# A change to a kernel

A Trainium2 kernel in raw Bass. Each change is traced through the code before it is run; then its result is given, and at the end why.

## The inputs

From the reference program:

~~~python
kernel_name = 'mk_xattn_seq_d2_seqx_r4_96f1b7'
~~~

The reference program's inputs, by name, type and shape:

~~~text
x: float32 [8, 256, 256]
ctx_1024: float32 [8, 256, 256]
L0_xattn_mmha_wq: float32 [256, 256]
L0_xattn_mmha_wq_b: float32 [256]
L0_xattn_mmha_wk: float32 [256, 256]
L0_xattn_mmha_wk_b: float32 [256]
L0_xattn_mmha_wv: float32 [256, 256]
L0_xattn_mmha_wv_b: float32 [256]
L0_xattn_mmha_wo: float32 [256, 256]
L0_xattn_mmha_wo_b: float32 [256]
L0_xattn_mha_wq: float32 [256, 256]
L0_xattn_mha_wq_b: float32 [256]
L0_xattn_mha_wk: float32 [256, 256]
L0_xattn_mha_wk_b: float32 [256]
L0_xattn_mha_wv: float32 [256, 256]
L0_xattn_mha_wv_b: float32 [256]
L0_xattn_mha_wo: float32 [256, 256]
L0_xattn_mha_wo_b: float32 [256]
L0_xattn_ln1_g: float32 [256]
L0_xattn_ln1_b: float32 [256]
L0_xattn_ln2_g: float32 [256]
L0_xattn_ln2_b: float32 [256]
L0_xattn_ln3_g: float32 [256]
L0_xattn_ln3_b: float32 [256]
L0_xattn_ffn_w1: float32 [256, 1024]
L0_xattn_ffn_b1: float32 [1024]
L0_xattn_ffn_w2: float32 [1024, 256]
L0_xattn_ffn_b2: float32 [256]
L1_xattn_sa_wq: float32 [256, 256]
L1_xattn_sa_bq: float32 [256]
L1_xattn_sa_wk: float32 [256, 256]
L1_xattn_sa_bk: float32 [256]
L1_xattn_sa_wv: float32 [256, 256]
L1_xattn_sa_bv: float32 [256]
L1_xattn_sa_wo: float32 [256, 256]
L1_xattn_sa_bo: float32 [256]
L1_xattn_ca_wq: float32 [256, 256]
L1_xattn_ca_bq: float32 [256]
L1_xattn_ca_wk: float32 [256, 256]
L1_xattn_ca_bk: float32 [256]
L1_xattn_ca_wv: float32 [256, 256]
L1_xattn_ca_bv: float32 [256]
L1_xattn_ca_wo: float32 [256, 256]
L1_xattn_ca_bo: float32 [256]
L1_xattn_ln1_g: float32 [256]
L1_xattn_ln1_b: float32 [256]
L1_xattn_ln2_g: float32 [256]
L1_xattn_ln2_b: float32 [256]
L1_xattn_ln3_g: float32 [256]
L1_xattn_ln3_b: float32 [256]
L1_xattn_router_w: float32 [256, 8]
L1_xattn_router_b: float32 [8]
L1_xattn_e_w1: float32 [8, 256, 1024]
L1_xattn_e_b1: float32 [8, 1024]
L1_xattn_e_w2: float32 [8, 1024, 256]
L1_xattn_e_b2: float32 [8, 256]
~~~

## The kernel

This version passes the check below. Parts that the changes do not touch are left out, as marked.

~~~python
from contextlib import ExitStack
import numpy as np
import concourse.bass as bass
from concourse import mybir
F32 = mybir.dt.float32
F32R = mybir.dt.float32r
BF16 = mybir.dt.bfloat16
U32 = mybir.dt.uint32
I32 = mybir.dt.int32
ALU = mybir.AluOpType
ACT = mybir.ActivationFunctionType
AX_X = mybir.AxisListType.X
P = 128
B, S, D = 8, 256, 256
H, DK = 16, 16
FF, E = 1024, 8
TILES = S // P
KC = D // P
FC = FF // P
HPC = H // KC
CALLS = 4
NCALL = CALLS * B
ALL_TILES = B * TILES
EPS = 1e-5
SCALE = DK ** -0.5
MASKED = -1e30
GROUP = 256
GT = GROUP // P
TOP = 2
REGION = 2 * B * S
EXPERT_TILES = REGION // GROUP
SLOT_TILES = (TOP * B * S + E * (GROUP - 1)) // GROUP
assert SLOT_TILES % 2 == 1
PAIRS = SLOT_TILES // 2
PLACES = SLOT_TILES + 2
X_TILES = E * EXPERT_TILES + 1
MORE = SLOT_TILES - E
TOKEN, EXPERT, SHARE = D, D + 1, D + 2
ROW = D + 3
SCATTERS = 16 * TOP * TILES
FILLED = 16 * E
FFN, FINAL = "ffn", "final"
PARTS = 3
Q_PART_OF_ROWS = (0, 0, 0, 1, 1, 2)
K_PART_OF_ROWS = (0, 1, 2, 0, 1, 0)
PRODUCT_ROWS = len(Q_PART_OF_ROWS) * DK
SHIFT_PARTS = 2
SCORE_ROWS = PRODUCT_ROWS + SHIFT_PARTS
CAUSAL = (True, False, True, False)
PRE, POST = (0, 1, FFN), (3, FINAL)
HALF = H // 2
CONTEXTS = 3
WORK_BANKS = 3
SLOT = 16
WARM = 40
WARM_HEAD, WARM_TURN, WARM_OUT_T, WARM_WO, WARM_FINAL_T, WARM_ROUTER, WARM_RANK, WARM_EXPERTS = 2, 5, 11, 7, 34, 5, 12, 75
LAG = {"scalar": {"T": 0.1, "q": 1.4, "k": 1.7, "v": 2.0, "out_T": 0.1, "up": 1.4, "head": 0.6, "shift": 0.5, "final_T": 0.5, "out": 1.4, "scale": 2.4},
       "vector": {"max": 0.6, "q": 2.2, "k": 1.9, "shift": 2.8, "wo": 1.6, "down": 0.4, "turn": 0.7, "ln": 0, "apply": 3.6, "router": 0.6, "rank": 1.0},
       "gpsimd": {"mask": 0.6, "bias": 0.2, "ln": 0, "gain": 3.3, "q": 3.7, "k": 2.9, "scatter": 0},
       "sync": {"q": 5.2, "k": 5.8, "shift": 0.5, "store": 0.2, "fetch": 0.3, "context": 0.1}}
AT = {"shares": (68.5, 71.5, 74.0, 77.0), "fill": 79.0, "ln": -7.4, "T": -1.9, "q": 0.4, "k": -0.9, "v": 6.4, "bias": 11.7, "context": 8.3, "max": 14.8, "shift": 28.3, "head": 32.8, "weigh0": 43.7,
      "weigh1": 50.0, "turn": 52.5, "out_T": 55.0, "wo": 56.5, "ffn_ln": 59.5, "ffn_T": 62.7, "ffn_bias": 67.4, "up": (68.0, 73.3, 75.1, 76.7),
      "down": (79.0, 81.5), "final_ln": 59.3, "final_T": 64.7, "store": 63.1, "router": 65.5, "rank": 67.7, "scatter": 85.5, "post_ln": -15.3}
PACE = {"max": 0.77, "head": 1.06}
def by_three(lane, stage):
    return stage in POST and lane < B - 1
def plan_norm(at, lane, stage):
    return [(at, kind, lane, stage) for kind in (("ln", "scale", "gain") if by_three(lane, stage) else ("ln", "apply"))]
def plan_call(n):
    c, lane = divmod(n, B)
    steps = [(AT[kind], kind, lane, c) for kind in ("T", "q", "k", "v", "bias", "shift", "turn", "out_T", "wo")]
    if c != 2:
        steps += plan_norm(AT["post_ln" if c in POST else "ln"], lane, c)
    if not CAUSAL[c] and c // 2 * B + lane + CONTEXTS < 2 * B:
        steps += [(AT["context"], "context", lane, c)]
    for kind in ("max", "head", "mask") if CAUSAL[c] else ("max", "head"):
        pass_of = "max" if kind == "max" else "head"
        steps += [(AT[pass_of] + PACE[pass_of] * h, kind, lane, (c, h)) for h in range(H)]
    for half in range(2):
        steps += [(AT[f"weigh{half}"], kind, lane, (c, half)) for kind in ("weigh", "out")]
    if c == 1:
        steps += plan_norm(AT["ffn_ln"], lane, FFN) + [(AT["ffn_T"], "T", lane, FFN), (AT["ffn_bias"], "bias", lane, FFN)]
        steps += [(at, kind, lane, j) for kind in ("up", "down") for j, at in enumerate(AT[kind])]
    elif c == CALLS - 1:
        steps += plan_norm(AT["final_ln"], lane, FINAL) + [(AT[kind], kind, lane, FINAL) for kind in ("final_T", "store", "router", "rank", "scatter")]
        steps += [(at, "share", lane, i) for i, at in enumerate(AT["shares"])]
        if lane in (B - 3, B - 2):
            steps += [(AT["fill"], "fill", lane, FINAL)]
    return [(n * SLOT + at, kind, lane, arg) for at, kind, lane, arg in steps]
def plan_fetches():
    steps = [(1.5, "fetch", 0, "rows")]
    steps += [(SLOT * (lane - 3) + 3.0, "fetch", lane, "x") for lane in range(3, B)]
    steps += [(SLOT * 3 + 2.0, "fetch", 0, ("w", 1)), (SLOT * 4 + 2.0, "fetch", 0, "ffn"), (SLOT * 6 + 2.0, "fetch", 0, "contexts"), (SLOT * 7 + 2.0, "fetch", 0, "router")]
    steps += [(SLOT * 11 + 12.0, "fetch", 0, ("w", 2)), (SLOT * 19 + 12.0, "fetch", 0, ("w", 3)), (SLOT * 23 + 2.0, "fetch", 0, "expert")]
    return steps
STEPS = sorted([step for n in range(NCALL) for step in plan_call(n)] + plan_fetches(), key=lambda step: step[0])
def count_steps():
    place, total = {}, {}
    for _, kind, lane, arg in STEPS:
        place[kind, lane, arg] = total.get(kind, 0)
        total[kind] = total.get(kind, 0) + 1
    return place, total
PLACE, TOTAL = count_steps()
USES = {"T": 1, "q": 1, "k": 1, "v": 1, "shift": 1, "turn": 2, "out_T": 1, "wo": 1, "up": 1, "down": 1, "final_T": 1, "router": 1, "rank": 1}
def count_work():
    uses, n = {}, 0
    for _, kind, lane, arg in STEPS:
        for j in range(USES.get(kind, 0)):
            uses[kind, lane, arg, j] = (n, n % WORK_BANKS, n // WORK_BANKS)
            n += 1
    return uses
WORK = count_work()
def build(nc, t, out):
    with ExitStack() as ctx:
        def sb(name, shape, dt=F32):
            return ctx.enter_context(nc.sbuf_tensor(name, shape, dt))
        x_rows = nc.dram_tensor("x_rows", [P * ALL_TILES + 2 * GROUP, D], F32).ap()
        slots_x = nc.dram_tensor("slots_x", [X_TILES * GROUP, ROW], F32).ap()
# ... lines 119 to 128 left out
def attention_part(nc, t, x_rows, slots_x, ident, minus_half, eps, w1, w2, b1_expert, tile_expert, tile_source):
    with ExitStack() as ctx:
        def sb(name, shape, dt=F32):
            return ctx.enter_context(nc.sbuf_tensor(name, shape, dt))
        def ring(n, name, shape, dt=F32):
            return [sb(f"{name}{i}", shape, dt) for i in range(n)]
        def psum(name):
            return ctx.enter_context(nc.psum_tensor(name, [P, 512], F32))
        def sem(name):
            return ctx.enter_context(nc.semaphore(name))
# ... lines 139 to 142 left out
        at = 0
        def of_columns(n):
            nonlocal at
            at += n
            return columns[:, at - n:at]
# ... lines 148 to 150 left out
        def of_row(i):
            return row[:, i * D:(i + 1) * D]
# ... lines 153 to 162 left out
        q_stack = ring(3, "q_stack", [P, H, S], BF16)
        k_stack = ring(3, "k_stack", [P, H, S], BF16)
        v = ring(3, "v", [P, TILES, H, 2 * DK])
        h = ring(2, "h", [P, TILES, D])
        hT = ring(2, "hT", [P, KC, S])
        h_of = {FFN: sb("h_ffn", [P, TILES, D])}
        hT_of = dict.fromkeys((FFN, FINAL), sb("hT_ffn_final", [P, KC, S]))
        u = ring(2, "u", [P, H // 4, S])
        q_part = [sb(f"q_part{i}", [P, KC, S], BF16) for i in range(PARTS)]
        k_part = [sb(f"k_part{i}", [P, KC, S], BF16) for i in range(PARTS)]
        q_rest, k_rest = (sb(n, [P, KC, S]) for n in ("q_rest", "k_rest"))
        iota_e = sb("router_iota", [P, E])
        before = sb("before", [P, P], BF16)
# ... lines 176 to 202 left out
        neg_max = sb("neg_max", [P, TILES, H])
        neg_max_T = [sb(f"neg_max_T{i}", [H, S], BF16) for i in range(SHIFT_PARTS)]
        probs = ring(H, "probs", [P, TILES * S])
        inv_sum = sb("inv_sum", [P, TILES, H])
        o = sb("o", [P, TILES, D])
        oT = sb("oT", [P, KC, S])
        hidden = sb("hidden", [P, FC, S])
        uses = ("main", FFN, FINAL)
        stats, mean_var, var_eps, rstd, offset = ({k: sb(f"{name}_{k}", [P, TILES] + more) for k in uses} for name, more in (("stats", [6]), ("mean_var", [2]), ("var_eps", []), ("rstd", []), ("offset", [])))
        def use(stage):
            return stage if stage in uses else "main"
        work = [psum(f"work{i}") for i in range(WORK_BANKS)]
        s1 = [psum(f"s1_{i}") for i in range(2)]
        s2 = [psum(f"s2_{i}") for i in range(2)]
        pv = psum("pv")
        consts = sem("consts")
        loaded_qk = [sem(f"loaded_qk{c}") for c in range(CALLS)]
        loaded_vo = [sem(f"loaded_vo{c}") for c in range(CALLS)]
        loaded_ffn = sem("loaded_ffn")
        loaded_columns = sem("loaded_columns")
        loaded_row = sem("loaded_row")
        loaded_router = sem("loaded_router")
        x_in = [sem(f"x_in{i}") for i in range(B)]
        context_in = [sem(f"context_in{i}") for i in range(CONTEXTS)]
        work_full = sem("work_full")
        work_free = [sem(f"work_free{i}") for i in range(WORK_BANKS)]
        var_ready = sem("var_ready")
        rstd_ready = sem("rstd_ready")
# ... lines 231 to 233 left out
        hT_ready = sem("hT_ready")
        q_part_ready = [sem(f"q_part{i}_ready") for i in range(PARTS)]
        k_part_ready = [sem(f"k_part{i}_ready") for i in range(PARTS)]
        q_rest_ready = sem("q_rest_ready")
        k_rest_ready = sem("k_rest_ready")
        maxima_ready = sem("maxima_ready")
        v_ready = sem("v_ready")
        q_stacked = [sem(f"q_stacked{i}") for i in range(3)]
        k_stacked = [sem(f"k_stacked{i}") for i in range(3)]
        shift_T_ready = [sem(f"shift_T{i}_ready") for i in range(SHIFT_PARTS)]
# ... lines 244 to 269 left out
        def nth(kind, lane, arg):
            return PLACE[kind, lane, arg] + 1
        def filled(kind, lane, arg, j=0):
            return WORK[kind, lane, arg, j][0] + 1
        def bank(kind, lane, arg, j=0):
            return work[WORK[kind, lane, arg, j][1]]
        def freed(kind, lane, arg, j=0):
            return work_free[WORK[kind, lane, arg, j][1]]
        def wait_past(engine, semaphore, count):
            if count > 0:
                engine.wait_ge(semaphore, count)
        def run(step, lag):
            own = [(when + lag.get(kind, 0), kind, lane, arg) for when, kind, lane, arg in STEPS if kind in step]
            for _, kind, lane, arg in sorted(own, key=lambda one: one[0]):
                step[kind](lane, arg)
        def wait_norm(engine, lane, stage):
            if by_three(lane, stage):
                engine.wait_ge(gained, nth("gain", lane, stage))
            else:
                engine.wait_ge(h_ready, nth("apply", lane, stage))
        def exps_done(n, hd):
            return n * H + hd + 1
        STACKED = 16 * len(Q_PART_OF_ROWS)
        block = ctx.enter_context(nc.Block())
        @block.sync
        def _(sp):
            def load_x(lane):
                sp.dma_start(x[lane], t["x"][lane]).then_inc(x_in[lane], 16)
            def load_qk(c):
                sp.dma_start(w_qk[c % 2][:], t["w_qk"][c]).then_inc(loaded_qk[c], 16)
            def load_vo(c):
                sp.dma_start(w_vo[c % 2][:], t["w_vo"][c]).then_inc(loaded_vo[c], 16)
            def load_context(m):
                sp.dma_start(cT[m % CONTEXTS][:], t["context"][m % B]).then_inc(context_in[m % CONTEXTS], 16)
# ... lines 304 to 308 left out
            def fetch(lane, what):
# ... lines 310 to 323 left out
                elif what == "expert":
# ... lines 325 to 327 left out
                    sp.dma_start(b1_expert[:, :, 0:FC], t["expert_b1"]).then_inc(expert_loaded, 16)
                else:
                    _, c = what
                    if c >= 2:
                        sp.wait_ge(work_full, filled("wo", B - 1, c - 2))
                    load_qk(c)
                    load_vo(c)
            def next_context(lane, c):
                sp.wait_ge(work_full, filled("v", lane, c))
                load_context(c // 2 * B + lane + CONTEXTS)
            def stack_rows(stack, part, part_of_rows, i, done):
                for block, p in enumerate(part_of_rows):
                    if p == i:
                        sp.dma_start(stack[block * DK:(block + 1) * DK], part[i][:]).then_inc(done, 16)
            def stack_q(lane, c):
                n = c * B + lane
                wait_past(sp, s2_full, (n - 2) * H)
                for i in range(PARTS):
                    sp.wait_ge(q_part_ready[i], nth("q", lane, c))
                    stack_rows(q_stack[n % 3], q_part, Q_PART_OF_ROWS, i, q_stacked[n % 3])
            def stack_k(lane, c):
                n = c * B + lane
                wait_past(sp, s2_full, (n - 2) * H)
                for i in range(PARTS):
                    sp.wait_ge(k_part_ready[i], nth("k", lane, c))
                    stack_rows(k_stack[n % 3], k_part, K_PART_OF_ROWS, i, k_stacked[n % 3])
            def stack_shift(lane, c):
                buf = (c * B + lane) % 3
                for i in range(SHIFT_PARTS):
                    sp.wait_ge(shift_T_ready[i], nth("shift", lane, c))
                    sp.dma_start(q_stack[buf][PRODUCT_ROWS + i:PRODUCT_ROWS + i + 1], neg_max_T[i][:]).then_inc(shift_stacked[buf], 16)
            def store(lane, _):
                wait_norm(sp, lane, FINAL)
                sp.dma_start(x_rows[0:P * ALL_TILES, :].rearrange("(p m) d -> p m d", p=P)[:, lane * TILES:(lane + 1) * TILES, :], x[lane]).then_inc(stored, 16)
            def fill(lane, _):
                later = lane == B - 2
                sp.wait_ge(counted, 2 if later else 1)
                if later:
                    sp.wait_ge(filled_rows, 16 + FILLED)
                for e in range(E):
                    at = sp.value_load(free_slot[int(later)][0:1, e:e + 1], min_val=0, max_val=E * REGION - 3 * GROUP)
                    if later:
                        sp.dma_start(slots_x[bass.ds(at, GROUP), :].rearrange("(p g) d -> p g d", g=GT), filler[:]).then_inc(filled_rows, 16)
                    else:
                        sp.dma_start(slots_x[bass.ds(at + GROUP, 2 * GROUP), :].rearrange("(r p g) d -> p r g d", r=2, g=GT), filler[:].unsqueeze(1).to_broadcast([P, 2, GT, ROW])).then_inc(filled_rows, 16)
            run({"fetch": fetch, "context": next_context, "q": stack_q, "k": stack_k, "shift": stack_shift, "store": store, "fill": fill}, LAG["sync"])
            sp.wait_ge(filled_rows, 16 + 2 * FILLED)
            sp.wait_ge(expert_loaded, 16 * 3)
            sp.wait_ge(stored, 16 * B)
            sp.wait_ge(scattered, SCATTERS * B)
        @block.gpsimd
        def _(pool):
            pool.memset(ident[:], 0.0)
# ... lines 381 to 386 left out
            def inverse_root(lane, stage):
                k = use(stage)
                pool.wait_ge(var_ready, nth("ln", lane, stage))
                if lane > 0 and by_three(lane - 1, stage):
                    pool.wait_ge(scaled, nth("scale", lane - 1, stage))
                pool.tensor_tensor(var_eps[k][:], mean_var[k][:, :, 1], eps[:], ALU.add)
# ... lines 393 to 401 left out
            def gain_and_shift(lane, stage):
                pool.wait_ge(scaled, nth("scale", lane, stage))
                pool.sem_inc(gate, 1)
                pool.tensor_tensor(x[lane][:], x[lane][:], gain[stage].unsqueeze(1).to_broadcast([P, TILES, D]), ALU.mult)
                pool.drain()
                pool.tensor_tensor(x[lane][:], x[lane][:], shift[stage].unsqueeze(1).to_broadcast([P, TILES, D]), ALU.add).then_inc(gained, 1)
# ... lines 408 to 426 left out
            def add_bias(lane, stage):
                if lane == 0 and stage == 0:
                    pool.wait_ge(loaded_row, 16)
                pool.wait_ge(work_full, filled("T", lane, stage))
                pool.tensor_tensor(x[lane], x[lane], bo[stage].unsqueeze(1).to_broadcast([P, TILES, D]), ALU.add).then_inc(x_biased, 1)
            def split_rest(kind, rest, part, rest_ready, ready):
                def step(lane, c):
                    pool.wait_ge(rest_ready, nth(kind, lane, c))
                    pool.sem_inc(gate, 1)
                    pool.tensor_copy(part[1][:], rest[:]).then_inc(ready[1], 1)
                    pool.drain()
                    pool.tensor_tensor(part[2][:], rest[:], part[1][:], ALU.subtract).then_inc(ready[2], 1)
                return step
            def mask(lane, arg):
                c, hd = arg
                pool.wait_ge(probs_ready, exps_done(c * B + lane, hd))
                pool.sem_inc(gate, 1)
                blocks = probs[hd][:].rearrange("p (k s) -> p k s", k=TILES)[:, :, 0:P]
                pool.affine_select(out=blocks, in_=blocks, compare_op=ALU.is_ge, fill=0.0, base=0, pattern=[[0, TILES], [1, P]], channel_multiplier=-1).then_inc(masked, 1)
            def scatter(lane, stage):
                pool.wait_ge(slots_ready, nth("rank", lane, stage))
                pool.wait_ge(shares_ready, lane + 1)
                if lane == B - 1:
                    pool.wait_ge(filled_rows, 16 + 2 * FILLED)
                pool.sem_inc(gate, 1)
                for i in range(TILES):
                    for j in range(TOP):
                        pool.indirect_dma_start(slots_x, bass.IndirectOffsetOnAxis(ap=slot_of[:, j, lane * TILES + i:lane * TILES + i + 1], axis=0), x_row[lane][:, i, :], None).then_inc(scattered, 16)
# ... lines 455 to 460 left out
        def _(pe):
            pe.wait_ge(consts, 1)
            def idle(turns, dst=pv):
                for _ in range(turns):
                    pe.transpose(dst[:, 0:P], ident[:], ident[:])
            def idle_at_end(lane, turns):
                if lane == B - 1:
                    pe.wait_ge(s1_free, NCALL * H)
                    idle(turns, s1[0])
            idle(WARM)
            def take(kind, lane, arg, j=0):
                wait_past(pe, freed(kind, lane, arg, j), WORK[kind, lane, arg, j][2])
                return bank(kind, lane, arg, j)
            def transpose_rows(dst, src):
                for k in range(KC):
                    for i in range(TILES):
                        last = pe.transpose(dst[:, k * S + i * P:k * S + (i + 1) * P], src[:, i, k * P:(k + 1) * P], ident[:])
                return last
            def rows_T(lane, stage):
                if stage == 2:
                    pe.wait_ge(x_ready, nth("down", lane, TILES - 1))
                    src = x[lane]
                else:
                    wait_norm(pe, lane, stage)
                    src = x[lane] if stage in POST else h_of.get(stage, h[lane % 2])
                transpose_rows(take("T", lane, stage), src).then_inc(work_full, 1)
            def project(kind, lane, c, w, src):
                dst = take(kind, lane, c)
                for half in range(KC):
                    for k in range(KC):
                        last = pe.matmul(dst[:, half * S:(half + 1) * S], w[:, k, half * P:(half + 1) * P], src[:, k, :], start=(k == 0), stop=(k == KC - 1))
                last.then_inc(work_full, 1)
            def source_of_keys(lane, c):
                return hT[lane % 2] if CAUSAL[c] else cT[(c // 2 * B + lane) % CONTEXTS]
            def project_q(lane, c):
                if lane == 0:
                    pe.wait_ge(loaded_qk[c], 16)
                pe.wait_ge(hT_ready, nth("T", lane, c))
                project("q", lane, c, w_qk[c % 2][:, 0], hT[lane % 2])
            def project_k(lane, c):
                if lane == 0:
                    pe.wait_ge(loaded_qk[c], 16)
                if CAUSAL[c]:
                    pe.wait_ge(hT_ready, nth("T", lane, c))
                else:
                    m = c // 2 * B + lane
                    pe.wait_ge(context_in[m % CONTEXTS], 16 * (m // CONTEXTS + 1))
                project("k", lane, c, w_qk[c % 2][:, 1], source_of_keys(lane, c))
            def project_rows(kind, lane, arg, w, src):
                dst = take(kind, lane, arg)
                for i in range(TILES):
                    for k in range(KC):
                        last = pe.matmul(dst[:, i * D:(i + 1) * D], src[:, k, i * P:(i + 1) * P], w[:, k, :], start=(k == 0), stop=(k == KC - 1))
                last.then_inc(work_full, 1)
            def project_v(lane, c):
                if lane == 0:
                    pe.wait_ge(loaded_vo[c], 16)
                project_rows("v", lane, c, w_vo[c % 2][:, 0], source_of_keys(lane, c))
                if lane == 0 and c == 0:
                    idle(2 * WARM)
            def scores_for_max(lane, arg):
                c, hd = arg
                n = c * B + lane
                if n == 0 and hd == 0:
                    pe.wait_ge(consts, 2)
                if hd == 0:
                    pe.wait_ge(q_stacked[n % 3], STACKED * (n // 3 + 1))
                    pe.wait_ge(k_stacked[n % 3], STACKED * (n // 3 + 1))
                wait_past(pe, s1_free, n * H + hd + 1 - len(s1))
                dst = s1[hd % 2]
                q, k = q_stack[n % 3][0:PRODUCT_ROWS, hd, :], k_stack[n % 3][0:PRODUCT_ROWS, hd, :]
                if CAUSAL[c]:
                    pe.matmul(dst[:, 0:S], q[:, P:S], k, start=True, stop=True)
                    last = pe.matmul(dst[:, S:S + P], q[:, 0:P], k[:, 0:P], start=True, stop=True)
                else:
                    for qt in range(TILES):
                        last = pe.matmul(dst[:, qt * S:(qt + 1) * S], q[:, qt * P:(qt + 1) * P], k, start=True, stop=True)
                last.then_inc(s1_full, 1)
            def shift_T(lane, c):
                pe.wait_ge(maxima_ready, c * B + lane + 1)
                dst = take("shift", lane, c)
                for qt in range(TILES):
                    last = pe.transpose(dst[0:H, qt * P:(qt + 1) * P], neg_max[:, qt, :], ident[:])
                last.then_inc(work_full, 1)
            def scores(lane, arg):
# ... lines 546 to 554 left out
                dst = s2[hd % 2]
                q, k = q_stack[n % 3][0:SCORE_ROWS, hd, :], k_stack[n % 3][0:SCORE_ROWS, hd, :]
                for kt in range(TILES):
                    q0 = kt * P if CAUSAL[c] else 0
                    last = pe.matmul(dst[:, kt * S:kt * S + S - q0], k[:, kt * P:(kt + 1) * P], q[:, q0:S], start=True, stop=True)
                last.then_inc(s2_full, 1)
            def weigh_values(lane, arg):
# ... lines 562 to 566 left out
                if CAUSAL[c]:
                    pe.wait_ge(masked, nth("mask", lane, (c, (half + 1) * HALF - 1)))
                else:
                    pe.wait_ge(probs_ready, exps_done(n, (half + 1) * HALF - 1))
                for g in range(HALF // 4):
                    for kt in range(TILES):
                        q0 = kt * P if CAUSAL[c] else 0
                        for j in range(4):
                            hd = half * HALF + 4 * g + j
# ... lines 576 to 578 left out
            def turn(lane, c):
                n = c * B + lane
                if n == NCALL - 1:
                    idle_at_end(lane, WARM_TURN)
                pe.wait_ge(u_ready, 2 * n + 2)
                for qt in range(TILES):
                    dst = take("turn", lane, c, qt)
                    for g in range(H // 4):
                        last = pe.transpose(dst[:, g * P:(g + 1) * P], u[n % 2][:, g, qt * P:(qt + 1) * P], ident[:])
                    last.then_inc(work_full, 1)
            def out_T(lane, c):
                if c == CALLS - 1:
                    idle_at_end(lane, WARM_OUT_T)
                pe.wait_ge(o_ready, nth("turn", lane, c))
                transpose_rows(take("out_T", lane, c), o).then_inc(work_full, 1)
            def out_project(lane, c):
                if c == CALLS - 1:
                    idle_at_end(lane, WARM_WO)
                pe.wait_ge(oT_ready, nth("out_T", lane, c))
                project_rows("wo", lane, c, w_vo[c % 2][:, 1], oT)
            def final_T(lane, stage):
                idle_at_end(lane, WARM_FINAL_T)
                wait_norm(pe, lane, stage)
                transpose_rows(take("final_T", lane, stage), x[lane]).then_inc(work_full, 1)
            def router(lane, stage):
                if lane == 0:
                    pe.wait_ge(loaded_router, 16)
                idle_at_end(lane, WARM_ROUTER)
                pe.wait_ge(final_T_ready, nth("final_T", lane, stage))
                dst = take("router", lane, stage)
                for i in range(TILES):
                    for k in range(KC):
                        last = pe.matmul(dst[:, i * E:(i + 1) * E], hT_of[FINAL][:, k, i * P:(i + 1) * P], router_w[:, k, :], start=(k == 0), stop=(k == KC - 1))
                last.then_inc(work_full, 1)
            def rank(lane, stage):
                idle_at_end(lane, WARM_RANK)
                pe.wait_ge(both_ready, nth("router", lane, stage))
                dst = take("rank", lane, stage)
                for i in range(TILES + 1):
                    here = dst[:, i * E:(i + 1) * E]
                    for j in range(i):
                        last = pe.matmul(here, ones[:], both[:, j * E:(j + 1) * E], start=(j == 0), stop=(j == i - 1 and i == TILES))
                    if i < TILES:
                        last = pe.matmul(here, before[:], both[:, i * E:(i + 1) * E], start=(i == 0), stop=True)
                last.then_inc(work_full, 1)
            def up(lane, j):
                if j == 0:
                    if lane == 0:
                        pe.wait_ge(loaded_ffn, 16 * 2)
                    pe.wait_ge(hT_ready, nth("T", lane, FFN))
                dst = take("up", lane, j)
                for m in range(2):
                    f = 2 * j + m
                    for k in range(KC):
                        last = pe.matmul(dst[:, m * S:(m + 1) * S], w1[:, k, f * P:(f + 1) * P], hT_of[FFN][:, k, :], start=(k == 0), stop=(k == KC - 1))
                last.then_inc(work_full, 1)
            def down(lane, i):
                pe.wait_ge(hidden_ready, nth("up", lane, FC // 2 - 1))
                dst = take("down", lane, i)
                for f in range(FC):
                    last = pe.matmul(dst[:, 0:D], hidden[:, f, i * P:(i + 1) * P], w2[:, f, :], start=(f == 0), stop=(f == FC - 1))
                last.then_inc(work_full, 1)
# ... lines 641 to 643 left out
            idle_at_end(B - 1, WARM_EXPERTS)
        @block.scalar
        def _(act):
            act.dma_start(columns[:], t["columns"]).then_inc(loaded_columns, 16)
            act.wait_ge(loaded_columns, 16)
            def rows_T(lane, stage):
                act.wait_ge(work_full, filled("T", lane, stage))
                for k in range(KC):
                    dst, src = hT_of.get(stage, hT[lane % 2])[:, k, :], bank("T", lane, stage)[:, k * S:(k + 1) * S]
                    if stage in PRE:
                        last = act.activation(dst, src, ACT.Identity, bias=pre_shift[stage][:, k:k + 1], scale=pre_gain[stage][:, k:k + 1])
                    else:
                        last = act.activation(dst, src, ACT.Copy)
                last.then_inc(freed("T", lane, stage), 1)
                act.drain()
                act.sem_inc(hT_ready, 1)
            def scale(lane, stage):
                k = use(stage)
                act.wait_ge(rstd_ready, nth("ln", lane, stage))
                for i in range(TILES):
                    last = act.activation(x[lane][:, i, :], x[lane][:, i, :], ACT.Identity, scale=rstd[k][:, i:i + 1], bias=offset[k][:, i:i + 1])
                last.then_inc(scaled, 1)
            def final_T(lane, stage):
                act.wait_ge(work_full, filled("final_T", lane, stage))
                act.activation(hT_of[FINAL][:].rearrange("p k s -> p (k s)"), bank("final_T", lane, stage)[:], ACT.Copy).then_inc(final_T_ready, 1)
                act.drain()
                act.sem_inc(freed("final_T", lane, stage), 1)
            def first_part(kind, dst, bias, ready, stacked):
                def step(lane, c):
                    n = c * B + lane
                    if n > 0:
                        act.wait_ge(stacked[(n - 1) % 3], STACKED * ((n - 1) // 3 + 1))
                    act.wait_ge(work_full, filled(kind, lane, c))
                    for half in range(KC):
                        last = act.activation(dst[:, half, :], bank(kind, lane, c)[:, half * S:(half + 1) * S], ACT.Identity, bias=bias[c][:, half:half + 1])
                    last.then_inc(ready, 1)
                return step
            def ones_rows(i):
                act.activation(k_stack[i][PRODUCT_ROWS:SCORE_ROWS].rearrange("p h s -> p (h s)"), ident[PRODUCT_ROWS:SCORE_ROWS, 0:1].to_broadcast([SHIFT_PARTS, H * S]), ACT.Identity, bias=1.0).then_inc(ones_made, 1)
            def shift_T(lane, c):
                act.wait_ge(work_full, filled("shift", lane, c))
                act.activation(neg_max_T[0][:], bank("shift", lane, c)[0:H, 0:S], ACT.Copy).then_inc(shift_T_ready[0], 1)
            def values(lane, c):
                if lane == 0 and c == 0:
                    act.wait_ge(consts, 2)
                act.wait_ge(work_full, filled("v", lane, c))
                act.activation(v[(c * B + lane) % 3][:, :, :, 0:DK], bank("v", lane, c)[:].rearrange("p (t h d) -> p t h d", t=TILES, d=DK), ACT.Copy).then_inc(freed("v", lane, c), 1)
                act.drain()
                act.sem_inc(v_ready, 1)
                if c == 0 and lane < len(k_stack) - 1:
                    ones_rows(lane + 1)
            def copy_out(lane, arg):
                c, half = arg
                n = c * B + lane
                act.wait_ge(weighed, 2 * n + half + 1)
                act.activation(u[n % 2][:, 2 * half:2 * half + 2, :].rearrange("p g s -> p (g s)"), pv[:], ACT.Copy).then_inc(u_ready, 1)
            def out_T(lane, c):
                act.wait_ge(work_full, filled("out_T", lane, c))
                for k in range(KC):
                    last = act.activation(oT[:, k, :], bank("out_T", lane, c)[:, k * S:(k + 1) * S], ACT.Identity, bias=bv[c][:, k:k + 1])
                last.then_inc(oT_ready, 1)
                act.drain()
                act.sem_inc(freed("out_T", lane, c), 1)
            def up(lane, j):
                act.wait_ge(work_full, filled("up", lane, j))
                for m in range(2):
                    f = 2 * j + m
                    act.activation(hidden[:, f, :], bank("up", lane, j)[:, m * S:(m + 1) * S], ACT.Relu, bias=b1[:, f:f + 1])
                act.drain()
                act.sem_inc(freed("up", lane, j), 1)
                act.sem_inc(hidden_ready, 1)
            def exps(lane, arg):
                c, hd = arg
                n = c * B + lane
                width = S + P if CAUSAL[c] else TILES * S
                act.wait_ge(s2_full, n * H + hd + 1)
                if hd % HALF == 0:
                    wait_past(act, weighed, 2 * (n - 1) + hd // HALF + 1)
                act.activation(probs[hd][:, 0:width], s2[hd % 2][:, 0:width], ACT.Exp, scale=SCALE).then_inc(probs_ready, 1)
            def share(lane, i):
                if i in (0, 2):
                    act.wait_ge(gaps_ready, 2 * lane + i // 2 + 1)
                    src = gap[:].rearrange("p t e -> p (t e)") if i == 0 else ratio[:]
                    act.activation(src, src, ACT.Exp).then_inc(exps_ready, 1)
            act.wait_ge(consts, 1)
            ones_rows(0)
            run({"v": values, "T": rows_T, "q": first_part("q", q_part[0], bq, q_part_ready[0], q_stacked), "k": first_part("k", k_part[0], bk, k_part_ready[0], k_stacked),
                 "shift": shift_T, "head": exps, "out": copy_out, "out_T": out_T, "up": up, "final_T": final_T, "scale": scale, "share": share}, LAG["scalar"])
        @block.vector
        def _(dve):
            def norm(lane, stage):
                if stage == 0:
                    dve.wait_ge(x_in[lane], 16)
                if stage == FFN:
                    wait_past(dve, work_full, filled("T", lane - 1, FFN) if lane else 0)
                k = use(stage)
                if lane > 0 and by_three(lane - 1, stage):
                    dve.wait_ge(rstd_ready, nth("ln", lane - 1, stage))
                for i in range(TILES):
                    dve.bn_stats(stats[k][:, i, :], x[lane][:, i, :])
# ... lines 744 to 748 left out
            def apply_norm(lane, stage):
                k = use(stage)
                if stage in POST:
                    for i in range(TILES):
                        dve.scalar_tensor_tensor(out=x[lane][:, i, :], in0=x[lane][:, i, :], scalar=mean_var[k][:, i, 0:1], in1=gain[stage], op0=ALU.subtract, op1=ALU.mult)
                    dve.drain()
                dve.wait_ge(rstd_ready, nth("ln", lane, stage))
                for i in range(TILES):
                    if stage in POST:
                        last = dve.scalar_tensor_tensor(out=x[lane][:, i, :], in0=x[lane][:, i, :], scalar=rstd[k][:, i:i + 1], in1=shift[stage], op0=ALU.mult, op1=ALU.add)
                    else:
                        last = dve.tensor_scalar(h_of.get(stage, h[lane % 2])[:, i, :], x[lane][:, i, :], mean_var[k][:, i, 0:1], rstd[k][:, i:i + 1], ALU.subtract, ALU.mult)
                last.then_inc(h_ready, 1)
                dve.drain()
            def rest(kind, first, dst, bias, first_ready, ready):
                def step(lane, c):
                    if lane == 0 and c == 0 and kind == "q":
                        dve.wait_ge(loaded_columns, 16)
                    dve.wait_ge(first_ready, nth(kind, lane, c))
                    for half in range(KC):
                        dve.scalar_tensor_tensor(out=dst[:, half, :], in0=bank(kind, lane, c)[:, half * S:(half + 1) * S], scalar=bias[c][:, half:half + 1],
                                                 in1=first[:, half, :], op0=ALU.add, op1=ALU.subtract)
                    dve.drain()
                    dve.sem_inc(ready, 1)
                    dve.sem_inc(freed(kind, lane, c), 1)
                return step
            def row_max(lane, arg):
                c, hd = arg
                n = c * B + lane
                dve.wait_ge(s1_full, n * H + hd + 1)
                src = s1[hd % 2]
                if CAUSAL[c]:
                    dve.tensor_tensor_reduce(src[:, 0:S], src[:, 0:S], mask_qk[:].rearrange("p b s -> p (b s)"), -1.0, -MASKED, ALU.add, ALU.min, neg_max[:, 1, hd:hd + 1])
                    dve.tensor_tensor_reduce(src[:, S:S + P], src[:, S:S + P], mask_qk[:, 1, :], -1.0, -MASKED, ALU.add, ALU.min, neg_max[:, 0, hd:hd + 1]).then_inc(s1_free, 1)
                else:
                    dve.tensor_reduce(neg_max[:, :, hd], src[:].rearrange("p (t s) -> p t s", t=TILES), AX_X, ALU.max, negate=True).then_inc(s1_free, 1)
                if hd == H - 1:
                    dve.drain()
                    dve.sem_inc(maxima_ready, 1)
            def rest_of_shift(lane, c):
                dve.wait_ge(shift_T_ready[0], nth("shift", lane, c))
                dve.tensor_tensor(neg_max_T[1][:], bank("shift", lane, c)[0:H, 0:S], neg_max_T[0][:], ALU.subtract).then_inc(shift_T_ready[1], 1)
                dve.drain()
                dve.sem_inc(freed("shift", lane, c), 1)
            def normalise(lane, c):
                for qt in range(TILES):
                    dve.wait_ge(work_full, filled("turn", lane, c, qt))
                    src = bank("turn", lane, c, qt)[:].rearrange("p (h e) -> p h e", e=2 * DK)
                    dve.reciprocal(inv_sum[:, qt, :], src[:, :, DK])
                    dve.drain()
                    dve.tensor_tensor(o[:, qt, :].rearrange("p (h d) -> p h d", d=DK), src[:, :, 0:DK],
                                      inv_sum[:, qt, :].unsqueeze(2).to_broadcast([P, H, DK]), ALU.mult).then_inc(freed("turn", lane, c, qt), 1)
                dve.drain()
                dve.sem_inc(o_ready, 1)
            def attended(lane, c):
                dve.wait_ge(work_full, filled("wo", lane, c))
                dve.wait_ge(x_biased, nth("bias", lane, c))
                dve.tensor_tensor(x[lane], x[lane], bank("wo", lane, c)[:].rearrange("p (t d) -> p t d", t=TILES), ALU.add).then_inc(freed("wo", lane, c), 1)
                dve.drain()
            def fed_forward(lane, i):
                dve.wait_ge(work_full, filled("down", lane, i))
                dve.wait_ge(x_biased, nth("bias", lane, FFN))
                dve.tensor_tensor(x[lane][:, i, :], x[lane][:, i, :], bank("down", lane, i)[:, 0:D], ALU.add).then_inc(x_ready, 1)
                dve.drain()
                dve.sem_inc(freed("down", lane, i), 1)
            def choose(lane, stage):
                dve.wait_ge(work_full, filled("router", lane, stage))
                src = bank("router", lane, stage)[:, 0:TILES * E].rearrange("p (t e) -> p t e", e=E)
                dve.tensor_tensor(logits[:], src, router_b.unsqueeze(1).to_broadcast([P, TILES, E]), ALU.add).then_inc(freed("router", lane, stage), 1)
                dve.drain()
                ordered = top[:]
# ... lines 820 to 844 left out
            def then(_):
                dve.drain()
# ... lines 847 to 889 left out
            def others(step):
                return lambda lane, stage: step(lane, stage) if (lane, stage) != (0, 0) else None
# ... lines 892 to 896 left out
def moe_part(nc, t, out, x_rows, slots_x, ident, minus_half, eps, w1_first, w2_first, b1, tile_expert, tile_source):
    with ExitStack() as ctx:
        def sb(name, shape, dt=F32):
            return ctx.enter_context(nc.sbuf_tensor(name, shape, dt))
        def two(name, shape, dt=F32):
            return [sb(f"{name}{i}", shape, dt) for i in range(2)]
        def sem(name):
            return ctx.enter_context(nc.semaphore(name))
# ... lines 905 to 925 left out
        bank = [ctx.enter_context(nc.psum_tensor(f"moe{i}", [P, 512], F32)) for i in range(8)]
# ... lines 927 to 957 left out
        QUARTERS = FC // 2
        ADDED = 16 * GT
        last_tile = SLOT_TILES - 1
        GAIN_BY_DVE = (3, 6)
        block = ctx.enter_context(nc.Block())
        @block.sync
        def _(sp):
            def expert(s):
                return sp.value_load(tile_expert[0:1, bass.ds(s, 1)], min_val=0, max_val=E - 1)
            def source(s):
                return sp.value_load(tile_source[0:1, bass.ds(s, 1)], min_val=0, max_val=E * EXPERT_TILES)
            def fetch_first(e, i):
                sp.dma_start(w1[i][:], t["expert_w1"][:, bass.ds(e * KC, KC), :]).then_inc(w1_loaded[i], 16)
            def fetch_second(e, i):
                sp.dma_start(w2[i][:], t["expert_w2"][:, bass.ds(e * FC, FC), :]).then_inc(w2_loaded[i], 16)
            def fetch_bias(e, i):
                sp.dma_start(b2_e[i][:].unsqueeze(1), t["expert_b2"][bass.ds(e, 1), :].partition_broadcast(P)).then_inc(b2_loaded[i], 16)
            def fetch_rows(at, i):
                sp.dma_start(rows[i][:], x_tiles[:, bass.ds(at * GT, GT), 0:D]).then_inc(rows_loaded[i], 16)
            def fetch_about(at, i):
                sp.dma_start(about[i][:], x_tiles[:, bass.ds(at * GT, GT), D:ROW]).then_inc(about_loaded[i], 16)
            def fetch_first_bias(e, i):
                sp.dma_start(b1_e[i][:].unsqueeze(1), b1[:, bass.ds(e, 1), :]).then_inc(b1_loaded[i], 16)
# ... lines 981 to 989 left out
            fetch_bias(1, 1)
            def step(n, i, e, at):
                sp.wait_ge(rows_T_full, n + 1)
                fetch_rows(at, i)
                sp.wait_ge(w1_lo_ready, (n + 1) * QUARTERS)
                fetch_first(e, i)
                sp.wait_ge(w2_lo_ready, (n + 1) * QUARTERS)
                fetch_second(e, i)
                sp.wait_ge(row_data_ready, n + 1)
                fetch_about(at, i)
                sp.wait_ge(hidden_ready, (n + 1) * QUARTERS)
                fetch_first_bias(e, i)
# ... lines 1002 to 1030 left out
            def add_rows(n, i, nth):
                pool.wait_ge(result_ready, n + 1)
                pool.sem_inc(gate, 1)
                pool.tensor_tensor(result[i][:], result[i][:], share[i][:].unsqueeze(2).to_broadcast([P, GT, D]), ALU.mult)
                pool.drain()
                pool.wait_ge(added[1 - i], ADDED * nth)
                pool.sem_inc(gate, 1)
                for m in range(GT):
                    pool.indirect_dma_start(x_rows, bass.IndirectOffsetOnAxis(ap=token[i][:, m:m + 1], axis=0), result[i][:, m, :], None, compute_op=ALU.add).then_inc(added[i], 16)
# ... lines 1040 to 1052 left out
            def inverse_root(pair):
                both = slice(pair * 2 * TILES, (pair + 1) * 2 * TILES)
                pool.wait_ge(var_ready, pair + 1)
                pool.tensor_tensor(rstd[:, both], var_eps[:, both], minus_half[:, 0:1].to_broadcast([P, 2 * TILES]), ALU.pow).then_inc(rstd_ready, 1)
            def gain_of(b):
                pool.wait_ge(normal_ready, b + 1)
                pool.tensor_tensor(z[b][:], z[b][:], gain[:].unsqueeze(1).to_broadcast([P, TILES, D]), ALU.mult).then_inc(gained, 1)
# ... lines 1060 to 1072 left out
            def turn(n, i, nth):
                pe.wait_ge(rows_loaded[i], 16 * nth)
                for k in range(KC):
                    for m in range(GT):
                        last = pe.transpose(turn_bank[i][:, k * GROUP + m * P:k * GROUP + (m + 1) * P], rows[i][:, m, k * P:(k + 1) * P], ident[:])
                last.then_inc(rows_T_full, 1)
            def pair_products(dst, lhs, rhs, first, end):
                for m, (a, b) in enumerate(((0, 0), (1, 0), (0, 1))):
                    last = pe.matmul(dst, lhs[a], rhs[b], start=first and m == 0, stop=end and m == 2)
                return last
# ... lines 1083 to 1095 left out
            def down(n, i):
                for m in range(GT):
                    for f in range(FC):
                        if m == 0 and f % 2 == 0:
                            pe.wait_ge(w2_lo_ready, n * QUARTERS + f // 2 + 1)
                            pe.wait_ge(hidden_lo_ready, n * QUARTERS + f // 2 + 1)
                        last = pair_products(down_bank[i][:, m * D:(m + 1) * D], [h[i][:, f, m * P:(m + 1) * P] for h in (hidden_hi, hidden_lo)],
                                             [w[i][:, f, :] for w in (w2_hi, w2_lo)], f == 0, f == FC - 1)
                last.then_inc(down_full, 1)
# ... lines 1105 to 1117 left out
            def first_high(i, nth, q):
                if q == 0 and nth is not None:
                    act.wait_ge(w1_loaded[i], 16 * nth)
                cols = slice(q * 2 * P, (q + 1) * 2 * P)
                act.activation(w1_hi[i][:, :, cols], w1[i][:, :, cols], ACT.Copy).then_inc(w1_hi_ready, 1)
            def second_high(i, nth):
                if nth is not None:
                    act.wait_ge(w2_loaded[i], 16 * nth)
                for q in range(QUARTERS):
                    act.activation(w2_hi[i][:, 2 * q:2 * q + 2, :], w2[i][:, 2 * q:2 * q + 2, :], ACT.Copy).then_inc(w2_hi_ready, 1)
            def rows_high(n, i):
                act.wait_ge(rows_T_full, n + 1)
                act.activation(rows_hi[i][:].rearrange("p k g -> p (k g)"), turn_bank[i][:], ACT.Copy).then_inc(rows_hi_ready, 1)
# ... lines 1131 to 1165 left out
            def first_low(s, i, q):
                dve.wait_ge(w1_hi_ready, s * QUARTERS + q + 1)
                cols = slice(q * 2 * P, (q + 1) * 2 * P)
                dve.tensor_tensor(w1_lo[i][:, :, cols], w1[i][:, :, cols], w1_hi[i][:, :, cols].bitcast(F32), ALU.subtract).then_inc(w1_lo_ready, 1)
            def second_low(s, i, q):
                dve.wait_ge(w2_hi_ready, s * QUARTERS + q + 1)
                dve.tensor_tensor(w2_lo[i][:, 2 * q:2 * q + 2, :], w2[i][:, 2 * q:2 * q + 2, :], w2_hi[i][:, 2 * q:2 * q + 2, :].bitcast(F32), ALU.subtract).then_inc(w2_lo_ready, 1)
            def rows_low(n, i):
                dve.wait_ge(rows_hi_ready, n + 1)
                dve.tensor_tensor(rows_lo[i][:].rearrange("p k g -> p (k g)"), turn_bank[i][:], rows_hi[i][:].bitcast(F32).rearrange("p k g -> p (k g)"), ALU.subtract).then_inc(rows_lo_ready, 1)
            def hidden_low(n, i, q):
                dve.wait_ge(hidden_hi_ready, n * QUARTERS + q + 1)
                dve.tensor_tensor(hidden_lo[i][:, 2 * q:2 * q + 2, :], hidden[:, 2 * q:2 * q + 2, :], hidden_hi[i][:, 2 * q:2 * q + 2, :].bitcast(F32), ALU.subtract).then_inc(hidden_lo_ready, 1)
            def row_data(i, nth, loads):
                dve.wait_ge(about_loaded[i], 16 * loads)
                dve.wait_ge(b1_loaded[i], 16 * loads)
                dve.wait_ge(added[i], ADDED * nth)
                dve.tensor_copy(token[i][:], about[i][:, :, 0].bitcast(U32))
                dve.tensor_scalar(chosen[i][:], about[i][:, :, 1], b1_e[i][:, FC:FC + 1], 1.0, ALU.is_equal, ALU.subtract)
                dve.drain()
                dve.tensor_tensor(chosen[i][:], chosen[i][:], about[i][:, :, 2], ALU.add)
                dve.drain()
                dve.scalar_tensor_tensor(out=share[i][:], in0=chosen[i][:], scalar=-1.0, in1=chosen[i][:], op0=ALU.mult, op1=ALU.max).then_inc(row_data_ready, 1)
            def add_bias(n, i, nth):
                dve.wait_ge(b2_loaded[i], 16 * nth)
                dve.wait_ge(down_full, n + 1)
                dve.tensor_tensor(result[i][:], down_bank[i][:].rearrange("p (g d) -> p g d", g=GT), b2_e[i][:].unsqueeze(1).to_broadcast([P, GT, D]), ALU.add).then_inc(result_ready, 1)
# ... lines 1193 to 1215 left out
            def moments(b):
                dve.wait_ge(z_loaded[b], 16)
                for m in range(TILES):
                    dve.bn_stats(stats[b][:, m, :], z[b][:, m, :])
                dve.drain()
                for m in range(TILES):
                    dve.bn_aggr(mean_var[:, b * TILES + m, :], stats[b][:, m, :])
            def variances(pair):
                both = slice(pair * 2 * TILES, (pair + 1) * 2 * TILES)
                moments(2 * pair)
                moments(2 * pair + 1)
                dve.drain()
                dve.tensor_scalar(var_eps[:, both], mean_var[:, both, 1], EPS, None, ALU.add).then_inc(var_ready, 1)
            def offset_of(pair):
                both = slice(pair * 2 * TILES, (pair + 1) * 2 * TILES)
                dve.wait_ge(rstd_ready, pair + 1)
                dve.scalar_tensor_tensor(out=offset[:, both], in0=mean_var[:, both, 0], scalar=-1.0, in1=rstd[:, both], op0=ALU.mult, op1=ALU.mult).then_inc(offset_ready, 1)
            def gain_of(b):
                dve.wait_ge(normal_ready, b + 1)
                dve.tensor_tensor(z[b][:], z[b][:], gain[:].unsqueeze(1).to_broadcast([P, TILES, D]), ALU.mult)
                dve.drain()
            def shift_of(b):
                if b in GAIN_BY_DVE:
                    gain_of(b)
                else:
                    dve.wait_ge(gained, b + 1 - sum(other < b for other in GAIN_BY_DVE))
                dve.tensor_tensor(z[b][:], z[b][:], shift[:].unsqueeze(1).to_broadcast([P, TILES, D]), ALU.add).then_inc(y_ready, 1)
# ... lines 1243 to 1251 left out
_OUT = ((B, S, D), "float32")
ATTENTION = [("L0_xattn_mmha_w{}", "L0_xattn_mmha_w{}_b"), ("L0_xattn_mha_w{}", "L0_xattn_mha_w{}_b"),
             ("L1_xattn_sa_w{}", "L1_xattn_sa_b{}"), ("L1_xattn_ca_w{}", "L1_xattn_ca_b{}")]
PRE_NORMS = ["L0_xattn_ln1", "L0_xattn_ln2", "L0_xattn_ln3"]
POST_NORMS = ["L1_xattn_ln1", "L1_xattn_ln2"]
def packed(a):
    def by_rows(w):
        return w.reshape(-1, P, w.shape[-1]).transpose(1, 0, 2)
    def by_heads(w):
        return by_rows(w).reshape(P, KC, HPC, KC, DK).transpose(0, 1, 3, 4, 2).reshape(P, KC, D)
    def column(v):
        return v.reshape(-1, P).T
    def column_by_heads(v):
        return v.reshape(HPC, KC, DK).transpose(1, 2, 0).reshape(KC, P).T
# ... lines 1266 to 1283 left out
def kernel(**inputs):
# ... lines 1285 to 1288 left out
    for name, value in packed({name: np.asarray(value) for name, value in inputs.items()}).items():
        a = np.ascontiguousarray(value)
        arrays[f"in_{name}"] = a
        tensors[name] = nc.dram_tensor(f"in_{name}", a.shape, mybir.dt.from_np(a.dtype), kind="ExternalInput").ap()
    out = nc.dram_tensor("out_0", _OUT[0], F32, kind="ExternalOutput").ap()
# ... lines 1294 to 1297 left out
~~~

## The check

Each version is built for the chip and then run in the instruction-level simulator with its race detector on. The run must end, and the outputs must be finite and agree with the reference within bounds. A version can fail by a data race, a semaphore race, a deadlock, NaN or inf, wrong values, a read of memory that it has not written, or a refusal by the build. The simulator fills memory that was never written with NaN and refuses most reads of bytes that still belong to an earlier tile. The race detector takes semaphore waits and drains, with what follows from them, as order. Queue order serves between TensorE's matmuls and transposes, except in the row-tile case below; on another engine it does not order a compute instruction's write after an earlier compute instruction's read, whatever the distance. It also counts as data races, when nothing orders them, two engines on one PSUM bank and 32-partition quadrant, reads included; two matmuls from different row tiles of one tiling mode into one bank and quadrant; and two Pool instructions in which different Q7 cores both read or both write the same 16 partitions, the cores being counted from each operand's start partition. A wait on an engine's compute instruction covers its earlier compute instructions. Most reads of SBUF or PSUM bytes last written under another tensor's name are refused, padding included.

## Change 1, to the kernel above

~~~diff
--- before.py
+++ after.py
@@ -50,7 +50,8 @@
 PRE, POST = (0, 1, FFN), (3, FINAL)
 HALF = H // 2
 CONTEXTS = 3
-WORK_BANKS = 3
+WORK_BANKS = 2
+FIRST_BANKS = 3
 SLOT = 16
 WARM = 40
 WARM_HEAD, WARM_TURN, WARM_OUT_T, WARM_WO, WARM_FINAL_T, WARM_ROUTER, WARM_RANK, WARM_EXPERTS = 2, 5, 11, 7, 34, 5, 12, 75
@@ -212,7 +213,7 @@
         def use(stage):
             return stage if stage in uses else "main"
         work = [psum(f"work{i}") for i in range(WORK_BANKS)]
-        s1 = [psum(f"s1_{i}") for i in range(2)]
+        s1 = [psum(f"s1_{i}") for i in range(FIRST_BANKS)]
         s2 = [psum(f"s2_{i}") for i in range(2)]
         pv = psum("pv")
         consts = sem("consts")
@@ -527,7 +528,7 @@
                     pe.wait_ge(q_stacked[n % 3], STACKED * (n // 3 + 1))
                     pe.wait_ge(k_stacked[n % 3], STACKED * (n // 3 + 1))
                 wait_past(pe, s1_free, n * H + hd + 1 - len(s1))
-                dst = s1[hd % 2]
+                dst = s1[(n * H + hd) % FIRST_BANKS]
                 q, k = q_stack[n % 3][0:PRODUCT_ROWS, hd, :], k_stack[n % 3][0:PRODUCT_ROWS, hd, :]
                 if CAUSAL[c]:
                     pe.matmul(dst[:, 0:S], q[:, P:S], k, start=True, stop=True)
@@ -776,7 +777,7 @@
                 c, hd = arg
                 n = c * B + lane
                 dve.wait_ge(s1_full, n * H + hd + 1)
-                src = s1[hd % 2]
+                src = s1[(n * H + hd) % FIRST_BANKS]
                 if CAUSAL[c]:
                     dve.tensor_tensor_reduce(src[:, 0:S], src[:, 0:S], mask_qk[:].rearrange("p b s -> p (b s)"), -1.0, -MASKED, ALU.add, ALU.min, neg_max[:, 1, hd:hd + 1])
                     dve.tensor_tensor_reduce(src[:, S:S + P], src[:, S:S + P], mask_qk[:, 1, :], -1.0, -MASKED, ALU.add, ALU.min, neg_max[:, 0, hd:hd + 1]).then_inc(s1_free, 1)
~~~

### Trace

1. The diff, in order.
- `WORK_BANKS = 2` (was 3) and new `FIRST_BANKS = 3`. The first feeds `count_work`, `work`, `work_free`.
- `s1` becomes three PSUM tensors instead of two.
- `scores_for_max`: `dst = s1[(n * H + hd) % FIRST_BANKS]`.
- `row_max`: `src` takes the same index.

2. PSUM space. Now work 2 + s1 3 + s2 2 + pv 1 = 8 banks of `[P, 512]` F32, 2 KiB each. The Trainium skill gives 8 banks per partition, so it fits, as 3+2+2+1 did.

3. Do the two sides of `s1` agree? Write n=0, hd=0,1,2 gives banks 0,1,2. For hd=3, bank 0, the wait is `n * H + hd + 1 - len(s1)` = 1, so `row_max` of hd 0 is done. At n=1, hd=0 the index is 16 % 3 = 1 and the wait is 14, covering head 13 (bank 1). Last: 511 % 3 = 1, wait 509, covering head 508 (bank 1). `row_max` uses the same formula and waits `s1_full`. `idle_at_end` writes `s1[0]` only after `s1_free` reaches 512. This part closes.

4. Can different increments meet a `work_free` wait? Use m waits `work_free[m % 2] >= m // 2`, which is every earlier use of that bank. Only one use per bank is outstanding, so no early count can satisfy it.

5. The ring is shallower: use m now needs use m-2 freed, by an in-order consumer queue. Ordinary slot, times in the call's own frame: T -1.9, k -0.9, q 0.4, turns 4.5, v 6.4, out_T 7.0, wo 8.5, previous shift 12.3. Consumers: q needs T (freed by `act` at -1.8). turn 0 needs k (`dve` at 1.0), turn 1 needs q (2.6), v needs turn 0 (5.2), wo needs v (8.4), and the next T needs wo (10.1). The next k at 15.1 needs shift, freed around 15.1. The nearest `row_max` after it on `dve` is 15.4, so nothing ahead of that free depends on this k. No cycle.

6. FFN slots: do the extra uses close a loop? Order: shift 12.3, up3 12.7, T 14.1, FFN T 14.7, down0 15.0, k 15.1, q 16.4, down1 17.5, up0 20.0, turns 20.5. T waits for the shift free, planned at 15.1 on `dve`. Ahead of it may sit the FFN `apply_norm` (15.1), whose printed wait is on `rstd_ready`, not a later PE product. Turn 1 waits for up0's free at 21.4 on `act`. The exponentials ahead of it need scores issued at 19.98 or earlier; the next score is 21.04, its exponential 21.64. Both late frees still arrive.

7. Final slots, lane 0 of c=3 (n=24) beside call n=28. PE times: T(28) 446.1, k(28) 447.1, q(28) 448.4, final_T 384+64.7 = 448.7, router 384+65.5 = 449.5. Uses before q(28): T/q/k/v of 28 calls 112, T and k of 28 2, shifts 27, turns 50, out_T 25, wo 25, FFN 8+32+16 = 56; sum 297. So q(28) is use 297 on bank 1, final_T 298 on bank 0, router 299 on bank 1.

8. What must router wait for? `take` waits `work_free[1] >= 149`. Uses 1, 3, ..., 297 are 149 uses, so q(28) must be freed. Its only free is `dve.sem_inc(freed(kind, lane, c), 1)` in `rest`; `first_part` on `act` frees nothing.

9. Where does that free stand on `dve`? `run` sorts by time plus lag. q: 448.4 + 2.2 = 450.6. Router: 449.5 + 0.6 = 450.1. So `choose` for lane 0 precedes `rest` of q(28), and `choose` begins with `dve.wait_ge(work_full, filled("router", lane, stage))`, count 300. The vector dictionary and part of `choose` are left out, but the lag entry "router" and the printed waits fix this order.

10. The cycle: router on PE waits for q(28)'s free. That free is behind `choose` on `dve`, and `choose` waits for router's product. No other instruction raises either count. With three banks, router needed k(28), freed at 449.0, ahead of `choose`; that slack is gone.

11. Forecast: the `s1` change is sound and PSUM fits. The first fault met is the cycle at router of lane 0 in call 24, independent of timing because each queue's order is fixed. Execution should stop there, before any output.

Verdict before the run: it deadlocks (chance of passing: 3 in 100).

### Result

The version deadlocked.

~~~text
DeadlockException: Deadlock detected!
simulate(): machine quiescent with 41 timeline(s) still parked — deadlock:
  core 0 I-11497: parked on SemWait { wait: SyncWait { sync_type: semaphore, id: 156, ant_name: Some("s2_full"), wait_mode: sem_ge_imm, wait_value: Some(418), wait_reg: None }, receive_overhead_ns: 8 }
  core 0 I-14306: parked on SemWait { wait: SyncWait { sync_type: semaphore, id: 124, ant_name: Some("work_full"), wait_mode: sem_ge_imm, wait_value: Some(300), wait_reg: None }, receive_overhead_ns: 7 }
  core 0 I-2487: parked on SemWait { wait: SyncWait { sync_type: semaphore, id: 130, ant_name: Some("scaled"), wait_mode: sem_ge_imm, wait_value: Some(7), wait_reg: None }, receive_overhead_ns: 8 }
[cut]
~~~

## Trying a fix

Steps 8 to 10 found this fault: `work_full` 300 is router's product, and `s2_full` 418 is call 26, head 1, planned after router. Router must follow `row_max` head 4's scores (449.88), ahead of q(28)'s free on `dve`; `choose` must follow that free. Moving `AT["router"]` supplies both.

~~~diff
--- before.py
+++ after.py
@@ -62,5 +62,5 @@
 AT = {"shares": (68.5, 71.5, 74.0, 77.0), "fill": 79.0, "ln": -7.4, "T": -1.9, "q": 0.4, "k": -0.9, "v": 6.4, "bias": 11.7, "context": 8.3, "max": 14.8, "shift": 28.3, "head": 32.8, "weigh0": 43.7,
       "weigh1": 50.0, "turn": 52.5, "out_T": 55.0, "wo": 56.5, "ffn_ln": 59.5, "ffn_T": 62.7, "ffn_bias": 67.4, "up": (68.0, 73.3, 75.1, 76.7),
-      "down": (79.0, 81.5), "final_ln": 59.3, "final_T": 64.7, "store": 63.1, "router": 65.5, "rank": 67.7, "scatter": 85.5, "post_ln": -15.3}
+      "down": (79.0, 81.5), "final_ln": 59.3, "final_T": 64.7, "store": 63.1, "router": 66.2, "rank": 67.7, "scatter": 85.5, "post_ln": -15.3}
 PACE = {"max": 0.77, "head": 1.06}
 def by_three(lane, stage):
~~~

Router of lane 0 moves to 450.2 and `choose` to 450.8. Before q(28)'s free at 450.6, `dve` needs only scores issued by 449.88, so both orders close. Lanes 1 to 3 repeat this spacing. Rank at 451.7 still follows, and turn 1 needs rank's free, likely at 452.7, ahead of `normalise` at 453.2. The use order and bank total stay as they were. The left-out parts of `choose` and rank carry the remaining risk. Chance of passing: 87 in 100.

The patched version passed the check.

The patched version passed: two banks in the work ring and three in `s1` ran to the end without deadlock or race. It was not run on a chip. The patch cures the fault and keeps the whole change; it gives up router's earlier place ahead of head 4's scores. "Router must follow" is too strong: a `q` lag of 1.6 on `dve` would plan the free at 450.0, ahead of both. Rank's free was a guess at left-out lines.

## Why change 1 failed

The rule comes from the code: each engine's instruction order is fixed, so a use that waits for an earlier free must not have its own consumer, or any consumer of later PE work, queued ahead of that free. A reuse distance of three had kept this true. A chip would hang too: the Trainium skill says matmuls start in program order and VectorE's queue is strict FIFO. Not run there.

The trace in hindsight. Steps 7 to 10 decided it and hold. Step 9 rested partly on left-out lines, and the passing run supports its order. Steps 5 and 6, on the ordinary and feed-forward calls, and step 3, on the `s1` indexing, are borne out by a run that reached the end. The trace stopped at `choose` and did not name `row_max` of call 27, head 4, planned at 450.48: its scores at 449.88 came after router, so delaying `choose` alone would have left a second cycle.

To carry over. When a shared PSUM ring is made shallower, recount for each use which earlier use must be freed, especially where extra uses enter the sequence, and check that the freeing engine's queue does not put the new use's consumer, a consumer of any later product of the same producer, or an instruction that depends on such a consumer on another engine, ahead of that free.
